# A change to a kernel

A Trainium2 kernel in raw Bass. Each change is traced through the code before it is run; then its result is given, and at the end why.

## The inputs

From the reference program:

~~~python
kernel_name = 'mk_vit_tower_d1_tok_img1024_r4_64fd41'
~~~

The reference program's inputs, by name, type and shape:

~~~text
x: float32 [4, 5, 128, 128]
L0_tok_W: float32 [320, 256]
L0_tok_gamma: float32 [256]
L0_attn_ln_w: float32 [256]
L0_attn_ln_b: float32 [256]
L0_attn_W_qkv: float32 [256, 768]
L0_attn_b_qkv: float32 [768]
L0_attn_W_proj: float32 [256, 256]
L0_attn_b_proj: float32 [256]
L0_ffn_router_w: float32 [256, 8]
L0_ffn_w_in: float32 [8, 256, 256]
L0_ffn_b_in: float32 [8, 256]
L0_ffn_w_out: float32 [8, 256, 256]
L0_ffn_b_out: float32 [8, 256]
~~~

## The kernel

This version passes the check below. Parts that the changes do not touch are left out, as marked.

~~~python
from contextlib import ExitStack
import concourse.bass as bass
from concourse import mybir
F32 = mybir.dt.float32
F32R = mybir.dt.float32r
BF16 = mybir.dt.bfloat16
U32 = mybir.dt.uint32
ALU = mybir.AluOpType
ACT = mybir.ActivationFunctionType
AX = mybir.AxisListType.X
P = 128
B, N, D, H, DH, E = 4, 256, 256, 16, 16, 8
NT = N // P
NC = D // P
KF = 107
NF = 3
EPS = 1e-5
SCALE = DH ** -0.5
Q_PIECE = [0, 0, 1, 1, 0, 2]
K_PIECE = [0, 1, 0, 1, 2, 0]
SLOTS = len(Q_PIECE)
MROW = SLOTS * DH
KSC = MROW + 3
G = 4
def build(nc, xT, w_tok, w_attn, w_in, w_out, columns, row_params, b_out, out):
    with ExitStack() as ctx:
        def sb(name, shape, dt=F32):
            return ctx.enter_context(nc.sbuf_tensor(name, shape, dt))
        def sem(name):
            return ctx.enter_context(nc.semaphore(name))
        bank = [ctx.enter_context(nc.psum_tensor(f"bank{i}", [P, 512], F32)) for i in range(8)]
        ps_s, ps_t, ps_l1 = bank[0:2], bank[2:4], bank[4:6]
        ps_l2, ps_x = bank[6], bank[7]
        cols = sb("cols", [P, P + E + 2 * NC + 4 + E * NC])
        at = [0]
        def columns_of(n):
            at[0] += n
            return cols[:, at[0] - n:at[0]]
        ident, iota, lnw, lnb, bqk = (columns_of(n) for n in (P, E, NC, NC, 4))
        bin_ = columns_of(E * NC).rearrange("p (e c) -> p e c", c=NC)
        rowp = sb("rowp", [P, 3 * D])
        gam, bv, bp = (rowp[:, i * D:(i + 1) * D] for i in range(3))
        bo = sb("bo", [E, D])
        nhalf = sb("nhalf", [P, NT])
        wt_hi, wt_lo = sb("wt_hi", [KF, NF, D], F32R), sb("wt_lo", [KF, NF, D], F32R)
        stage_a = sb("stage_a", [P, NC * (4 * P + 2 * D + E)])
        wa_raw = stage_a[:].rearrange("p (c n) -> p c n", c=NC)
        qk = stage_a[:, 0:4 * N].rearrange("p (m n) -> p m n", m=4)
        qk_r = stage_a[:, 4 * N:8 * N].rearrange("p (m n) -> p m n", m=4)
        wa_hi = sb("wa_hi", [P, NC, 4 * P + D + D + P], F32R)
        wa_lo = sb("wa_lo", [P, NC, 4 * P + D + D + P], F32R)
        OV, OP, OR = 4 * P, 4 * P + D, 4 * P + 2 * D
        stage_i = sb("stage_i", [P, E * NC * D])
        wi_raw = stage_i[:].rearrange("p (e c n) -> p e c n", e=E, c=NC)
        probs = stage_i[:].rearrange("p (h t n) -> p h t n", h=2 * G, t=NT)
        wi_hi = sb("wi_hi", [P, E, NC, D], F32R)
# ... lines 57 to 63 left out
        def part(a):
            used[0] += a * D
            return stage_o[:, used[0] - a * D:used[0]].rearrange("p (a n) -> p a n", a=a)
# ... lines 67 to 77 left out
        h0 = sb("h0", [P, NT, D])
        z = sb("z", [P, NT, D])
        zn = sb("zn", [P, NT, D])
        x2 = zn
        resid = [sb(f"resid{i}", [P, NT, D]) for i in range(2)]
        znT = sb("znT", [P, NC, N])
        znT_hi, znT_lo = sb("znT_hi", [P, NC, N], F32R), sb("znT_lo", [P, NC, N], F32R)
        piece = [sb(f"piece{i}", [P, 4, N], BF16) for i in range(3)]
        q_st = sb("q_st", [P, H, N], BF16)
        k_st = sb("k_st", [P, H, N], BF16)
        v_aug = sb("v_aug", [P, NT, H, 2 * DH])
        neg_max = sb("neg_max", [P, NT, H])
        m_row = sb("m_row", [H // 2, 3, N], BF16)
        m_rem = sb("m_rem", [H // 2, N])
        o_rs = sb("o_rs", [P, NT, H])
        oT_hi, oT_lo = sb("oT_hi", [P, NC, N], F32R), sb("oT_lo", [P, NC, N], F32R)
        x2T_hi, x2T_lo = ([sb(f"x2T_{n}{i}", [P, NC, N], F32R) for i in range(2)] for n in ("hi", "lo"))
        lg_max = sb("lg_max", [P, NT])
        ex = sb("ex", [P, NT, E])
        ex_sum = sb("ex_sum", [P, NT])
        ex_rs = sb("ex_rs", [P, NT])
        pr = sb("pr", [P, NT, E])
        top_p = sb("top_p", [P, NT, 8])
        top_i = sb("top_i", [P, NT, 8], U32)
        top_f = sb("top_f", [P, NT, 8])
        gate_a, gate_b = sb("gate_a", [P, NT, E]), sb("gate_b", [P, NT, E])
        gate = [sb(f"gate{i}", [P, NT, E]) for i in range(2)]
        g_hi, g_lo = ([sb(f"g_{n}{i}", [P, NC, N], F32R) for i in range(2)] for n in ("hi", "lo"))
        d_x = sem("d_x")
        d_wt, d_wa, d_wi, d_wo, d_out = sem("d_wt"), sem("d_wa"), sem("d_wi"), sem("d_wo"), sem("d_out")
        d_cols, d_rowp, d_bo = sem("d_cols"), sem("d_rowp"), sem("d_bo")
        d_stack = sem("d_stack")
        d_m = [sem(f"d_m{i}") for i in range(2)]
        dve_own, s_xlo, s_wt, s_wa = sem("dve_own"), sem("s_xlo"), sem("s_wt"), sem("s_wa")
        s_mv, s_zn, s_vaug, s_max, s_mrow, s_h1 = sem("s_mv"), sem("s_zn"), sem("s_vaug"), sem("s_max"), sem("s_mrow"), sem("s_h1")
        s_resid, s_on, s_otlo, s_x2, s_x2lo = sem("s_resid"), sem("s_on"), sem("s_otlo"), sem("s_x2"), sem("s_x2lo")
        s_lgmax, s_gate, s_gateT, s_accini, s_acc = sem("s_lgmax"), sem("s_gate"), sem("s_gateT"), sem("s_accini"), sem("s_acc")
        s_ones, s_wahi, s_wihi, s_wohi = sem("s_ones"), sem("s_wahi"), sem("s_wihi"), sem("s_wohi")
        s_tok, s_znTp, s_qkp, s_vp = sem("s_tok"), sem("s_znTp"), sem("s_qkp"), sem("s_vp")
        s_S, s_mT, s_ST, s_pv = sem("s_S"), sem("s_mT"), sem("s_ST"), sem("s_pv")
        s_oTp, s_onTp, s_proj, s_x2Tp = sem("s_oTp"), sem("s_onTp"), sem("s_proj"), sem("s_x2Tp")
        s_lgTp, s_lgp, s_gTp, s_bo = sem("s_lgTp"), sem("s_lgp"), sem("s_gTp"), sem("s_bo")
        s_l1, s_l2 = sem("s_l1"), sem("s_l2")
        s_znT, s_p0, s_qkf, s_exp = sem("s_znT"), sem("s_p0"), sem("s_qkf"), sem("s_exp")
        s_oT, s_othi, s_x2hi, s_lgT, s_ex = sem("s_oT"), sem("s_othi"), sem("s_x2hi"), sem("s_lgT"), sem("s_ex")
        s_gelu, s_ghi, s_weighted = sem("s_gelu"), sem("s_ghi"), sem("s_weighted")
        pool_own, s_rstd, s_znhi, s_znlo, s_wilo, s_wolo, s_nhalf, s_glo = (
            sem("pool_own"), sem("s_rstd"), sem("s_znhi"), sem("s_znlo"), sem("s_wilo"), sem("s_wolo"),
            sem("s_nhalf"), sem("s_glo"))
        s_rem, s_p1, s_p2 = ([sem(f"s_{n}{i}") for i in range(2)] for n in ("rem", "p1_", "p2_"))
        STACKED = 16 * 2 * SLOTS
        out_v = out.rearrange("b (t p) d -> b p t d", p=P)
        def half(bk, i):
            return bk[:, i * N:(i + 1) * N]
        def both(bk):
            return bk[:, :].rearrange("p (t n) -> p t n", n=N)
        def two(i):
            return slice(2 * i, 2 * i + 2)
        def ps_tok(b):
            return ps_l2 if b == 1 else ps_x
        def ps_qk(b, i):
            return {(0, 1): ps_l1[0], (1, 0): ps_l1[0], (1, 1): ps_l1[1]}.get((b, i), ps_x)
        def ps_v(b):
            return {0: ps_l1[1], 1: ps_l2}.get(b, ps_x)
        def ps_expert(b, e):
            return ps_x if b == B - 1 and e % 2 else ps_l2
        block = ctx.enter_context(nc.Block())
        @block.sync
        def _(sp):
            def load_x(b):
                if b >= 1:
                    sp.wait_ge(s_xlo, b)
                sp.dma_start(x_raw[:], xT[:, :, b * N:(b + 1) * N]).then_inc(d_x, 16)
            def stack(b):
                if b >= 1:
                    sp.wait_ge(s_ST, H * b)
                for i, (st, table) in enumerate(((q_st, Q_PIECE), (k_st, K_PIECE))):
                    for pc in range(3):
                        if pc == 0:
                            sp.wait_ge(s_p0, 2 * b + i + 1)
                        else:
                            sp.wait_ge((s_p1, s_p2)[pc - 1][i], b + 1)
                        for s in range(SLOTS):
                            if table[s] == pc:
                                dst = st[s * DH:(s + 1) * DH, :, :].rearrange("d (h m) n -> d h (m n)", m=2)
                                sp.dma_start(dst, piece[pc][:, two(i), :]).then_inc(d_stack, 16)
            def max_rows(b, hh):
                sp.wait_ge(s_mrow, 2 * b + hh + 1)
                for r in range(3):
                    sp.dma_start(q_st[MROW + r:MROW + r + 1, hh * 8:hh * 8 + 8, :],
                                 m_row[:, r, :]).then_inc(d_m[hh], 16)
            sp.dma_start(wt_raw, w_tok).then_inc(d_wt, 16)
            load_x(0)
            sp.dma_start(stage_a[:], w_attn).then_inc(d_wa, 16)
            sp.dma_start(stage_i[:], w_in).then_inc(d_wi, 16)
            load_x(1)
            sp.wait_ge(s_wt, 1)
            sp.dma_start(wo_raw, w_out).then_inc(d_wo, 16)
            load_x(2)
            stack(0)
            for t in range(B + 1):
                if t < B:
                    for hh in range(2):
                        max_rows(t, hh)
                if t + 3 < B:
                    load_x(t + 3)
                if t + 1 < B:
                    stack(t + 1)
                if t >= 1:
                    sp.wait_ge(s_acc, E * t)
                    sp.dma_start(out_v[t - 1], acc[(t - 1) % 2][:]).then_inc(d_out, 16)
            sp.wait_ge(d_out, 16 * B)
        @block.gpsimd
        def _(pool):
            n_own = [0]
            def link(ins):
                n_own[0] += 1
                ins.then_inc(pool_own, 1)
                pool.wait_ge(pool_own, n_own[0])
            def rsqrt(k):
                pool.wait_ge(s_mv, k + 1)
                link(pool.tensor_scalar(var_eps[:], mv[:, :, 1], EPS, None, ALU.add))
                pool.tensor_tensor(rstd[:], var_eps[:], nhalf[:], ALU.pow).then_inc(s_rstd, 1)
            def g_low(b, e):
                k = E * b + e
                pool.wait_ge(s_gelu, k + 1)
                pool.wait_ge(s_ghi, k + 1)
                if k >= 2:
                    pool.wait_ge(s_l2, k - 1)
                pool.tensor_tensor(g_lo[e % 2][:], g[e % 2][:], g_hi[e % 2][:].bitcast(F32), ALU.subtract).then_inc(s_glo, 1)
            def add_weighted(b, e):
                n_weighted[0] += 1
                pool.wait_ge(s_weighted, n_weighted[0])
                if e == 0:
                    pool.wait_ge(s_accini, b + 1)
                else:
                    pool.wait_ge(s_acc, E * b + e)
                pool.tensor_tensor(acc[b % 2][:], weighted[:], acc[b % 2][:], ALU.add).then_inc(s_acc, 1)
# ... lines 216 to 219 left out
            pool.wait_ge(s_ones, 1)
            pool.memset(k_st[MROW:KSC, :, :], 1.0).then_inc(s_ones, 1)
            pool.wait_ge(s_ones, 2)
            def wi_low(experts, last=False):
                ins = pool.tensor_tensor(wi_lo[:, experts], wi_raw[:, experts], wi_hi[:, experts].bitcast(F32), ALU.subtract)
                if last:
                    ins.then_inc(s_wilo, 1)
            def wo_low(experts, last=False):
                ins = pool.tensor_tensor(wo_lo[:, experts], wo_raw[:, experts], wo_hi[:, experts].bitcast(F32), ALU.subtract)
                if last:
                    ins.then_inc(s_wolo, 1)
# ... lines 231 to 265 left out
        def _(act):
            act.dma_start(cols[:], columns).then_inc(d_cols, 16)
            act.dma_start(rowp[:], row_params.partition_broadcast(P)).then_inc(d_rowp, 16)
            act.dma_start(bo[:], b_out).then_inc(d_bo, 16)
            def znT_out(b):
                act.wait_ge(s_znTp, b + 1)
                if b == 0:
                    act.wait_ge(d_cols, 16)
                if b >= 1:
                    act.wait_ge(s_znlo, b)
                    act.wait_ge(s_znhi, b)
                act.activation(znT[:, 0, :], half(ps_tok(b), 0), ACT.Identity, bias=lnb[:, 0:1], scale=lnw[:, 0:1])
                act.activation(znT[:, 1, :], half(ps_tok(b), 1), ACT.Identity, bias=lnb[:, 1:2],
                               scale=lnw[:, 1:2]).then_inc(s_znT, 1)
            def qk_out(b, i):
                act.wait_ge(s_qkp, 2 * b + i + 1)
                if b >= 1:
                    act.wait_ge(d_stack, STACKED * b)
                    act.wait_ge(s_rem[i], b)
                for m in range(2):
                    last = act.activation(piece[0][:, 2 * i + m, :], half(ps_qk(b, i), m), ACT.Identity,
                                          bias=bqk[:, 2 * i + m:2 * i + m + 1])
                last.then_inc(s_p0, 1)
                for m in range(2):
                    last = act.activation(qk[:, 2 * i + m, :], half(ps_qk(b, i), m), ACT.Identity,
                                          bias=bqk[:, 2 * i + m:2 * i + m + 1])
                last.then_inc(s_qkf, 1)
            def exp(b, h):
                act.wait_ge(s_ST, H * b + h + 1)
                if b == 0 and h == 0:
                    act.wait_ge(s_wilo, 1)
                if H * b + h >= 2 * G:
                    act.wait_ge(s_pv, (H * b + h - 2 * G) // G + 1)
                act.activation(probs[:, h % (2 * G), :, :], both(ps_t[h % 2]), ACT.Exp, scale=SCALE).then_inc(s_exp, 1)
            def o_out(b):
                act.wait_ge(s_pv, G * (b + 1))
                if b == 0:
                    act.wait_ge(s_wolo, 1)
                if b >= 1:
                    act.wait_ge(s_onTp, b)
                for i in range(2):
                    last = act.activation(oT[:, 2 * i:2 * i + 2, :], both(ps_s[i]), ACT.Copy)
                last.then_inc(s_oT, 1)
            def oT_high(b):
                act.wait_ge(s_onTp, b + 1)
                if b >= 1:
                    act.wait_ge(s_proj, b)
                act.activation(oT_hi[:], both(ps_s[0]), ACT.Copy).then_inc(s_othi, 1)
            def x2T_high(b):
                act.wait_ge(s_x2Tp, b + 1)
                if b >= 2:
                    act.wait_ge(s_l1, E * (b - 1))
                act.activation(x2T_hi[b % 2][:], both(ps_t[0]), ACT.Copy).then_inc(s_x2hi, 1)
            def logits(b):
                act.wait_ge(s_lgTp, b + 1)
                if b >= 1:
                    act.wait_ge(s_lgp, b)
                act.activation(lgT, ps_t[1][0:E, 0:N], ACT.Copy).then_inc(s_lgT, 1)
            def logits_exp(b):
                act.wait_ge(s_lgmax, b + 1)
                for tt in range(NT):
                    last = act.activation(ex[:, tt, :], ps_t[0][:, tt * E:(tt + 1) * E], ACT.Exp, bias=lg_max[:, tt:tt + 1])
                last.then_inc(s_ex, 1)
            def gelu(b, e):
                k = E * b + e
                act.wait_ge(s_l1, k + 1)
                if k >= 2:
                    act.wait_ge(s_glo, k - 1)
                for hc in range(NC):
                    last = act.activation(g[e % 2][:, hc, :], half(ps_l1[e % 2], hc), ACT.Gelu_apprx_tanh,
                                          bias=bin_[:, e, hc:hc + 1])
                last.then_inc(s_gelu, 1)
                act.wait_ge(s_gelu, k + 1)
                if k >= 2:
                    act.wait_ge(s_l2, k - 1)
                act.activation(g_hi[e % 2][:], g[e % 2][:], ACT.Copy).then_inc(s_ghi, 1)
            def weigh(b, e):
                act.wait_ge(s_l2, E * b + e + 1)
                if e == 0:
                    act.wait_ge(s_gate, b + 1)
                if b > 0 or e > 0:
                    act.wait_ge(s_acc, E * b + e)
                for tt in range(NT):
                    last = act.activation(weighted[:, tt, :], half(ps_expert(b, e), tt), ACT.Copy,
                                          scale=gate[b % 2][:, tt, e:e + 1])
                last.then_inc(s_weighted, 1)
            act.wait_ge(d_wa, 16)
            act.activation(wa_hi[:, :, 0:OR + E], wa_raw, ACT.Copy).then_inc(s_wahi, 1)
            act.wait_ge(d_wi, 16)
            act.activation(wi_hi[:], wi_raw, ACT.Copy).then_inc(s_wihi, 1)
            znT_out(0)
            act.wait_ge(d_wo, 16)
            act.activation(wo_hi[:], wo_raw, ACT.Copy).then_inc(s_wohi, 1)
            qk_out(0, 0)
            qk_out(0, 1)
            for t in range(B + 1):
                now, front, moe = t < B, 1 <= t < B - 1, t >= 1
                if t == 0:
                    znT_out(1)
                    qk_out(1, 0)
                if moe:
                    gelu(t - 1, 0)
                if t >= 2:
                    weigh(t - 2, 7)
                if moe:
                    gelu(t - 1, 1)
                    weigh(t - 1, 0)
                    gelu(t - 1, 2)
                    weigh(t - 1, 1)
                    gelu(t - 1, 3)
                if now:
                    for h in range(H):
                        exp(t, h)
                        if t == 0 and h == 5:
                            qk_out(1, 1)
                if now:
                    o_out(t)
                if moe:
                    gelu(t - 1, 4)
                if front:
                    znT_out(t + 1)
                if now:
                    oT_high(t)
                if moe:
                    gelu(t - 1, 5)
                if front:
                    qk_out(t + 1, 0)
                if moe:
                    gelu(t - 1, 6)
                if front:
                    qk_out(t + 1, 1)
                if now:
                    x2T_high(t)
# ... lines 399 to 404 left out
        def _(dve):
            n_own = [0]
            def link(ins):
                n_own[0] += 1
                ins.then_inc(dve_own, 1)
                dve.wait_ge(dve_own, n_own[0])
            def moments(src, k, meanwhile=None):
                for tt in range(NT):
                    ins = dve.bn_stats(stats[:, tt, :], src[:, tt, :])
                link(ins)
                if k >= 1:
                    dve.wait_ge(s_rstd, k)
                for tt in range(NT):
                    ins = dve.bn_aggr(mv[:, tt, :], stats[:, tt, :])
                ins.then_inc(s_mv, 1)
                if meanwhile:
                    meanwhile()
                dve.wait_ge(s_rstd, k + 1)
            def normed(dst, src):
                for tt in range(NT):
                    ins = dve.tensor_scalar(dst[:, tt, :], src[:, tt, :], mv[:, tt, 0:1], rstd[:, tt:tt + 1],
                                            ALU.subtract, ALU.mult)
                return ins
            def split_x(b):
                dve.wait_ge(d_x, 16 * (b + 1))
                if b >= 1:
                    dve.wait_ge(s_tok, b)
                link(dve.tensor_copy(x_hi[:], x_raw[:]))
                dve.tensor_tensor(x_lo[:], x_raw[:], x_hi[:].bitcast(F32), ALU.subtract).then_inc(s_xlo, 1)
            def wa_low(cols_, chunk):
                dve.wait_ge(s_wahi, 1)
                dve.tensor_tensor(wa_lo[:, chunk, cols_], wa_raw[:, chunk, cols_], wa_hi[:, chunk, cols_].bitcast(F32),
                                  ALU.subtract).then_inc(s_wa, 1)
            def first_norm(b, meanwhile=None):
                dve.wait_ge(s_tok, b + 1)
                tok = both(ps_tok(b))
                moments(tok, ln_index(b, 0), meanwhile)
                link(normed(z, tok))
                if b == 0:
                    dve.wait_ge(d_rowp, 16)
                for tt in range(NT):
                    ins = dve.tensor_tensor(h0[:, tt, :], z[:, tt, :], gam, ALU.mult)
                link(ins)
            def later_norms(b, meanwhile=(None, None)):
                moments(h0, ln_index(b, 1), meanwhile[0])
                link(normed(z, h0))
                moments(z, ln_index(b, 2), meanwhile[1])
                if b >= 1:
                    dve.wait_ge(s_znTp, b)
                if b >= 2:
                    dve.wait_ge(s_x2Tp, b - 1)
                normed(zn, z).then_inc(s_zn, 1)
            def residual(b):
                dve.wait_ge(s_zn, b + 1)
                link(dve.tensor_tensor(z[:], z[:], h0[:], ALU.add))
                for tt in range(NT):
                    ins = dve.tensor_tensor(resid[b % 2][:, tt, :], z[:, tt, :], bp, ALU.add)
                ins.then_inc(s_resid, 1)
                dve.wait_ge(s_resid, b + 1)
            def zn_split(b):
                dve.wait_ge(s_znT, b + 1)
                if b >= 1:
                    dve.wait_ge(s_vp, b)
                dve.tensor_copy(znT_hi[:], znT[:]).then_inc(s_znhi, 1)
                dve.wait_ge(s_znhi, b + 1)
                dve.tensor_tensor(znT_lo[:], znT[:], znT_hi[:].bitcast(F32), ALU.subtract).then_inc(s_znlo, 1)
            def pieces(b, i):
                dve.wait_ge(s_p0, 2 * b + i + 1)
# ... lines 473 to 475 left out
                dve.tensor_tensor(qk_r[:, two(i), :], qk[:, two(i), :], piece[0][:, two(i), :],
                                  ALU.subtract).then_inc(s_rem[i], 1)
                dve.wait_ge(s_rem[i], b + 1)
                if b >= 1:
# ... lines 480 to 482 left out
                dve.tensor_tensor(piece[2][:, two(i), :], qk_r[:, two(i), :], piece[1][:, two(i), :],
                                  ALU.subtract).then_inc(s_p2[i], 1)
            def v_out(b):
                dve.wait_ge(s_vp, b + 1)
                if b == 0:
                    dve.wait_ge(s_ones, 2)
                    dve.wait_ge(d_rowp, 16)
                if b >= 1:
                    dve.wait_ge(s_pv, G * b)
                for tt in range(NT):
                    ins = dve.tensor_tensor(v_aug[:, tt, :, 0:DH],
                                            half(ps_v(b), tt).rearrange("p (h d) -> p h d", d=DH),
                                            bv.rearrange("p (h d) -> p h d", d=DH), ALU.add)
                ins.then_inc(s_vaug, 1)
            def head_max(b, h):
                dve.wait_ge(s_S, H * b + h + 1)
                if h == 0 and b >= 1:
                    dve.wait_ge(s_mT, 2 * b)
                dve.tensor_reduce(neg_max[:, :, h], both(ps_s[h % 2]), AX, ALU.max, negate=True).then_inc(s_max, 1)
            def max_pieces(b, hh):
                k = 2 * b + hh
                dve.wait_ge(s_mT, k + 1)
                if k >= 1:
                    dve.wait_ge(d_m[(k - 1) % 2], 48 * ((k - 1) // 2 + 1))
                src = ps_x[0:H // 2, 0:N]
                link(dve.tensor_copy(m_row[:, 0, :], src))
                link(dve.tensor_tensor(m_rem[:], src, m_row[:, 0, :], ALU.subtract))
                link(dve.tensor_copy(m_row[:, 1, :], m_rem[:]))
                dve.tensor_tensor(m_row[:, 2, :], m_rem[:], m_row[:, 1, :], ALU.subtract).then_inc(s_mrow, 1)
            def add_expert(b, e):
                k = E * b + e
                dve.wait_ge(s_l2, k + 1)
                a = acc[b % 2]
                if e == 0:
                    dve.wait_ge(s_accini, b + 1)
                else:
                    dve.wait_ge(s_acc, k)
                for tt in range(NT):
                    ins = dve.scalar_tensor_tensor(out=a[:, tt, :], in0=half(ps_expert(b, e), tt), scalar=gate[b % 2][:, tt, e:e + 1],
                                                   in1=a[:, tt, :], op0=ALU.mult, op1=ALU.add)
                ins.then_inc(s_acc, 1)
            def normalise(b):
                dve.wait_ge(s_oTp, b + 1)
                heads = [ps_t[tt][:, :].rearrange("p (h d) -> p h d", d=2 * DH) for tt in range(NT)]
                for tt in range(NT):
                    ins = dve.reciprocal(o_rs[:, tt, :], heads[tt][:, :, DH])
                link(ins)
                for tt in range(NT):
                    ins = dve.tensor_tensor(o_n[:, tt, :].rearrange("p (h d) -> p h d", d=DH), heads[tt][:, :, 0:DH],
                                            o_rs[:, tt, :].unsqueeze(2).to_broadcast([P, H, DH]), ALU.mult)
                ins.then_inc(s_on, 1)
            def oT_low(b):
                dve.wait_ge(s_othi, b + 1)
                dve.tensor_tensor(oT_lo[:], both(ps_s[0]), oT_hi[:].bitcast(F32), ALU.subtract).then_inc(s_otlo, 1)
            def attn_out(b, meanwhile):
                h1 = acc[b % 2]
                dve.wait_ge(s_proj, b + 1)
                if b >= 2:
                    dve.wait_ge(d_out, 16 * (b - 1))
                dve.tensor_tensor(h1[:], both(ps_s[1]), resid[b % 2][:], ALU.add).then_inc(s_h1, 1)
                dve.wait_ge(s_h1, b + 1)
                moments(h1, ln_index(b, 3), meanwhile)
                dve.wait_ge(s_znTp, min(b + 2, B))
                if b >= 1:
                    dve.wait_ge(s_x2Tp, b)
                normed(x2, h1).then_inc(s_x2, 1)
            def x2T_low(b):
                dve.wait_ge(s_x2hi, b + 1)
                dve.tensor_tensor(x2T_lo[b % 2][:], both(ps_t[0]), x2T_hi[b % 2][:].bitcast(F32),
                                  ALU.subtract).then_inc(s_x2lo, 1)
            def logits_max(b):
                dve.wait_ge(s_lgp, b + 1)
                lg = ps_t[0][:, 0:NT * E].rearrange("p (t e) -> p t e", e=E)
                dve.tensor_reduce(lg_max[:], lg, AX, ALU.max, negate=True).then_inc(s_lgmax, 1)
            def gates(b):
                dve.wait_ge(s_ex, b + 1)
# ... lines 559 to 564 left out
                for tt in range(NT):
                    ins = dve.max_index(top_i[:, tt, :], top_p[:, tt, :], pr[:, tt, :])
                link(ins)
                link(dve.tensor_copy(top_f[:], top_i[:]))
                if b == 0:
                    dve.wait_ge(d_cols, 16)
                for tt in range(NT):
                    for i, dst in enumerate((gate_a, gate_b)):
                        ins = dve.tensor_scalar(dst[:, tt, :], iota, top_f[:, tt, i:i + 1], top_p[:, tt, i:i + 1],
                                                ALU.is_equal, ALU.mult)
                link(ins)
                dve.tensor_tensor(gate[b % 2][:], gate_a[:], gate_b[:], ALU.add).then_inc(s_gate, 1)
            def gates_transposed(b):
                dve.wait_ge(s_gTp, b + 1)
                dve.tensor_copy(gateT, ps_t[1][0:E, 0:N]).then_inc(s_gateT, 1)
            def first_acc(b):
                dve.wait_ge(s_bo, b + 1)
                dve.tensor_tensor(acc[b % 2][:], both(ps_t[0]), acc[b % 2][:], ALU.add).then_inc(s_accini, 1)
            dve.wait_ge(d_wt, 16)
            link(dve.tensor_copy(wt_hi[:], wt_raw[:]))
            dve.tensor_tensor(wt_lo[:], wt_raw[:], wt_hi[:].bitcast(F32), ALU.subtract).then_inc(s_wt, 1)
            split_x(0)
            link(dve.memset(wa_hi[:, :, OR + E:OR + P].bitcast(F32), 0.0))
            link(dve.memset(wa_lo[:, :, OR + E:OR + P].bitcast(F32), 0.0))
            first_norm(0, lambda: wa_low(slice(0, OV), slice(0, 1)))
            later_norms(0, (lambda: wa_low(slice(0, OV), slice(1, 2)), lambda: split_x(1)))
            residual(0)
            wa_low(slice(OV, OR + E), slice(0, NC))
            zn_split(0)
            first_norm(1)
            pieces(0, 0)
            pieces(0, 1)
            v_out(0)
            later_norms(1)
            for t in range(B + 1):
                now, front, moe = t < B, 1 <= t < B - 1, t >= 1
                def heads(h, t=t):
                    if t < B and (t != 1 or h >= 8):
                        head_max(t, h)
                        head_max(t, h + 1)
                heads(0)
                heads(2)
                if moe:
                    gates_transposed(t - 1)
                heads(4)
                if moe:
                    first_acc(t - 1)
                heads(6)
                heads(8)
                if now:
                    max_pieces(t, 0)
                heads(10)
                heads(12)
                if t == 0:
                    zn_split(1)
                heads(14)
                if now:
                    max_pieces(t, 1)
                if moe:
                    add_expert(t - 1, 2)
                if front:
                    first_norm(t + 1)
                    later_norms(t + 1)
                    residual(t + 1)
                if t == 0:
                    residual(1)
                    pieces(1, 0)
                    pieces(1, 1)
                if t + 2 < B:
                    split_x(t + 2)
# ... lines 635 to 646 left out
                if now:
                    attn_out(t, (lambda b=t + 1: pieces(b, 0)) if front else
                             (lambda: (head_max(1, 0), head_max(1, 1))) if t == 0 else None)
                if t == 0:
                    head_max(1, 2)
                    head_max(1, 3)
                if moe:
                    add_expert(t - 1, 5)
# ... lines 655 to 675 left out
        def _(pe):
            def product(o, pairs):
                for i, (w, x) in enumerate(pairs):
                    mm = pe.matmul(o, w, x, start=(i == 0), stop=(i == len(pairs) - 1))
                return mm
            def three(w_hi, w_lo, x_hi_, x_lo_):
                return [(w_hi, x_hi_), (w_lo, x_hi_), (w_hi, x_lo_)]
            def tok(b):
                pe.wait_ge(s_xlo, b + 1)
                if b == 0:
                    pe.wait_ge(s_wt, 1)
                if b >= 2:
                    pe.wait_ge(s_mrow, 2 * b)
                for tt in range(NT):
                    c = slice(tt * P, (tt + 1) * P)
                    mm = product(half(ps_tok(b), tt), [
                        pr for f in range(NF)
                        for pr in three(x_hi[:, f, c], x_lo[:, f, c], wt_hi[:, f, :], wt_lo[:, f, :])])
                mm.then_inc(s_tok, 1)
            def zn_transposes(b):
                pe.wait_ge(s_zn, b + 1)
                if b == 0:
                    pe.wait_ge(d_cols, 16)
                for c in range(NC):
                    for tt in range(NT):
                        mm = pe.transpose(ps_tok(b)[:, c * N + tt * P:c * N + (tt + 1) * P],
                                          zn[:, tt, c * P:(c + 1) * P], ident)
                mm.then_inc(s_znTp, 1)
            def qk_product(b, i):
# ... lines 705 to 711 left out
                elif b == 1:
                    pe.wait_ge(s_vaug, 1)
                elif b >= 2:
                    pe.wait_ge(s_qkf, 2 * b + 1)
# ... lines 716 to 721 left out
            def v_product(b):
                if b == 0:
                    pe.wait_ge(s_wa, 3)
                if b >= 2:
                    pe.wait_ge(s_qkf, 2 * b + 2)
                for tt in range(NT):
                    t_ = slice(tt * P, (tt + 1) * P)
                    mm = product(half(ps_v(b), tt), [
                        pr for c in range(NC)
                        for pr in three(znT_hi[:, c, t_], znT_lo[:, c, t_], wa_hi[:, c, OV:OP], wa_lo[:, c, OV:OP])])
                mm.then_inc(s_vp, 1)
            def scores(b, h):
                if h == 0:
                    pe.wait_ge(d_stack, STACKED * (b + 1))
                    if b >= 1:
                        pe.wait_ge(s_h1, b)
                if H * b + h >= 2:
                    pe.wait_ge(s_max, H * b + h - 1)
                for tt in range(NT):
                    mm = pe.matmul(half(ps_s[h % 2], tt), q_st[0:MROW, h, tt * P:(tt + 1) * P],
                                   k_st[0:MROW, h, :], start=True, stop=True)
                mm.then_inc(s_S, 1)
            def max_transposes(b, hh):
                pe.wait_ge(s_max, H * b + 8 * hh + 8)
                if hh == 0 and b == 0:
                    pe.wait_ge(s_qkf, 1)
                elif hh == 0 and b >= 2:
                    pe.wait_ge(s_vaug, b + 1)
                else:
                    pe.wait_ge(s_mrow, 2 * b + hh)
                for tt in range(NT):
                    mm = pe.transpose(ps_x[0:H // 2, tt * P:(tt + 1) * P], neg_max[:, tt, 8 * hh:8 * hh + 8], ident)
                mm.then_inc(s_mT, 1)
            def scores_t(b, h):
                if h % 8 == 0:
                    pe.wait_ge(d_m[h // 8], 48 * (b + 1))
                if h == 0 and b == 0:
                    pe.wait_ge(s_ones, 2)
                if h == 0 and b >= 1:
                    pe.wait_ge(s_accini, b)
                if H * b + h >= 2:
                    pe.wait_ge(s_exp, H * b + h - 1)
                for tt in range(NT):
                    mm = pe.matmul(half(ps_t[h % 2], tt), k_st[0:KSC, h, tt * P:(tt + 1) * P],
                                   q_st[0:KSC, h, :], start=True, stop=True)
                mm.then_inc(s_ST, 1)
            def pv(b, gr):
                pe.wait_ge(s_exp, H * b + G * (gr + 1))
                if gr == 0:
                    pe.wait_ge(s_vaug, b + 1)
                    pe.wait_ge(s_max, H * (b + 1))
                for tt in range(NT):
                    for j in range(G):
                        h = G * gr + j
                        mm = pe.matmul(ps_s[gr // 2][32 * j:32 * j + 32, (gr % 2) * N:(gr % 2 + 1) * N],
                                       v_aug[:, tt, h, :], probs[:, h % (2 * G), tt, :],
                                       start=(tt == 0), stop=(tt == NT - 1))
                mm.then_inc(s_pv, 1)
            def o_transposes(b):
                pe.wait_ge(s_oT, b + 1)
                pe.wait_ge(s_exp, H * (b + 1))
                for tt in range(NT):
                    for gr in range(G):
                        mm = pe.transpose(ps_t[tt][:, gr * P:(gr + 1) * P], oT[:, gr, tt * P:(tt + 1) * P], ident)
                mm.then_inc(s_oTp, 1)
            def on_transposes(b):
                pe.wait_ge(s_on, b + 1)
                for c in range(NC):
                    for tt in range(NT):
                        mm = pe.transpose(ps_s[0][:, c * N + tt * P:c * N + (tt + 1) * P],
                                          o_n[:, tt, c * P:(c + 1) * P], ident)
                mm.then_inc(s_onTp, 1)
            def projection(b):
                pe.wait_ge(s_othi, b + 1)
                pe.wait_ge(s_otlo, b + 1)
                for tt in range(NT):
                    t_ = slice(tt * P, (tt + 1) * P)
                    mm = product(half(ps_s[1], tt), [
                        pr for c in range(NC)
                        for pr in three(oT_hi[:, c, t_], oT_lo[:, c, t_], wa_hi[:, c, OP:OR], wa_lo[:, c, OP:OR])])
                mm.then_inc(s_proj, 1)
            def x2_transposes(b):
                pe.wait_ge(s_x2, b + 1)
                for c in range(NC):
                    for tt in range(NT):
                        mm = pe.transpose(ps_t[0][:, c * N + tt * P:c * N + (tt + 1) * P],
                                          x2[:, tt, c * P:(c + 1) * P], ident)
                mm.then_inc(s_x2Tp, 1)
            def router(b):
                pe.wait_ge(s_x2hi, b + 1)
                pe.wait_ge(s_x2lo, b + 1)
                rt = slice(OR, OR + P)
                product(ps_t[1][:, 0:N], [
                    pr for c in range(NC)
                    for pr in three(wa_hi[:, c, rt], wa_lo[:, c, rt], x2T_hi[b % 2][:, c, :], x2T_lo[b % 2][:, c, :])
                ]).then_inc(s_lgTp, 1)
            def logits_transposes(b):
                pe.wait_ge(s_lgT, b + 1)
                for tt in range(NT):
                    mm = pe.transpose(ps_t[0][:, tt * E:(tt + 1) * E], lgT[:, tt * P:(tt + 1) * P], ident[0:E, 0:E])
                mm.then_inc(s_lgp, 1)
            def gate_transposes(b):
                pe.wait_ge(s_gate, b + 1)
                for tt in range(NT):
                    mm = pe.transpose(ps_t[1][0:E, tt * P:(tt + 1) * P], gate[b % 2][:, tt, :], ident)
                mm.then_inc(s_gTp, 1)
            def b_out_product(b):
                pe.wait_ge(s_gateT, b + 1)
                if b == 0:
                    pe.wait_ge(d_bo, 16)
                for tt in range(NT):
                    mm = pe.matmul(half(ps_t[0], tt), gateT[:, tt * P:(tt + 1) * P], bo[:], start=True, stop=True)
                mm.then_inc(s_bo, 1)
            def layer1(b, e):
                k = E * b + e
                if k == 0:
                    pe.wait_ge(s_wilo, 1)
                if k < 2:
                    pe.wait_ge(s_qkf, 3 + k)
                if k >= 2:
                    pe.wait_ge(s_gelu, k - 1)
                for hc in range(NC):
                    hs = slice(hc * P, (hc + 1) * P)
                    mm = product(half(ps_l1[e % 2], hc), [
                        pr for c in range(NC)
                        for pr in three(wi_hi[:, e, c, hs], wi_lo[:, e, c, hs],
                                        x2T_hi[b % 2][:, c, :], x2T_lo[b % 2][:, c, :])])
                mm.then_inc(s_l1, 1)
            def layer2(b, e):
                k = E * b + e
                pe.wait_ge(s_ghi, k + 1)
                if k == 0:
                    pe.wait_ge(s_wolo, 1)
                    pe.wait_ge(s_vaug, 2)
                pending = k - 2 if b == B - 1 and e >= 2 else k - 1
                if pending >= 0:
                    if pending % E in BY_POOL and not (pending // E == B - 1 and pending % E == 7):
                        pe.wait_ge(s_weighted, weighted_before(pending) + 1)
                    else:
                        pe.wait_ge(s_acc, pending + 1)
                for tt in range(NT):
                    t_ = slice(tt * P, (tt + 1) * P)
                    for i, (hc, w) in enumerate([(hc, w) for w in (wo_hi, wo_lo) for hc in range(NC)]):
                        pe.matmul(half(ps_expert(b, e), tt), g_hi[e % 2][:, hc, t_], w[:, e, hc, :], start=(i == 0), stop=False)
                    pe.wait_ge(s_glo, k + 1)
                    for hc in range(NC):
                        mm = pe.matmul(half(ps_expert(b, e), tt), g_lo[e % 2][:, hc, t_], wo_hi[:, e, hc, :],
                                       start=False, stop=(hc == NC - 1))
                mm.then_inc(s_l2, 1)
            tok(0)
            zn_transposes(0)
            tok(1)
            qk_product(0, 0)
            qk_product(0, 1)
            v_product(0)
            for t in range(B + 1):
                now, front, moe = t < B, 1 <= t < B - 1, t >= 1
                def heads(h, t=t):
                    if t < B and (t != 1 or h >= 8):
                        scores(t, h)
                        scores(t, h + 1)
                heads(0)
                if t == 0:
                    zn_transposes(1)
                if moe:
                    layer1(t - 1, 0)
                heads(2)
                if moe:
                    layer1(t - 1, 1)
                    gate_transposes(t - 1)
                heads(4)
                if moe:
                    layer2(t - 1, 0)
                    b_out_product(t - 1)
                heads(6)
                if moe:
                    layer1(t - 1, 2)
                heads(8)
                if now:
                    max_transposes(t, 0)
                heads(10)
                if moe:
                    layer2(t - 1, 1)
                heads(12)
                heads(14)
                if t == 0:
                    qk_product(1, 0)
                if moe:
                    layer1(t - 1, 3)
                if now:
                    max_transposes(t, 1)
                if now:
                    scores_t(t, 0)
# ... lines 915 to 919 left out
                if now:
                    for h in range(2, H):
                        scores_t(t, h)
                        if h % G == G - 1 and h >= 2 * G - 1:
                            pv(t, h // G - 1)
                        if t == 0 and h == 4:
                            qk_product(1, 1)
                        if t == 0 and h == 10:
                            v_product(1)
                        if moe and h in (3, 9):
                            layer1(t - 1, 4 + h // 6)
                    pv(t, G - 1)
                if moe and not now:
                    layer1(t - 1, 4)
                if moe:
                    layer2(t - 1, 3)
                if moe and not now:
                    layer1(t - 1, 5)
                if now:
# ... lines 939 to 983 left out
BY_POOL = (0, 1, 7)
def weighted_before(k):
    return sum(j % E in BY_POOL for j in range(k))
def ln_index(b, i):
    if i < 3:
        return i if b == 0 else 3 + 4 * (b - 1) + i
    return 3 + 4 * b + (3 if b + 1 < B else 0)
def kernel(x, L0_tok_W, L0_tok_gamma, L0_attn_ln_w, L0_attn_ln_b, L0_attn_W_qkv, L0_attn_b_qkv,
# ... lines 992 to 998 left out
    def chunks(a):
        padded = np.zeros((KF * NF, a.shape[1]), a.dtype)
        padded[:320] = a
        return padded.reshape(NF, KF, -1).transpose(1, 0, 2)
    def rows(a):
        return a.reshape(NC, P, -1).transpose(1, 0, 2)
# ... lines 1005 to 1007 left out
    arrays = {
# ... lines 1009 to 1014 left out
        "columns": np.concatenate([
            np.eye(P, dtype=f32), np.tile(np.arange(E, dtype=f32), (P, 1)),
# ... lines 1017 to 1023 left out
    ins, args = {}, []
    for name, a in arrays.items():
        ins[name + "_dram"] = np.ascontiguousarray(a)
        args.append(nc.dram_tensor(name + "_dram", a.shape, mybir.dt.from_np(a.dtype), kind="ExternalInput").ap())
    args.append(nc.dram_tensor("out_dram", (B, N, D), F32, kind="ExternalOutput").ap())
# ... lines 1029 to 1032 left out
~~~

## The check

Each version is built for the chip and then run in the instruction-level simulator with its race detector on. The run must end, and the outputs must be finite and agree with the reference within bounds. A version can fail by a data race, a semaphore race, a deadlock, NaN or inf, wrong values, a read of memory that it has not written, or a refusal by the build. The simulator fills memory that was never written with NaN and refuses most reads of bytes that still belong to an earlier tile.

## Change 1, to the kernel above

~~~diff
--- before.py
+++ after.py
@@ -41,6 +41,7 @@
         rowp = sb("rowp", [P, 3 * D])
         gam, bv, bp = (rowp[:, i * D:(i + 1) * D] for i in range(3))
         bo = sb("bo", [E, D])
+        ident_b = sb("ident_b", [P, P], BF16)
         nhalf = sb("nhalf", [P, NT])
         wt_hi, wt_lo = sb("wt_hi", [KF, NF, D], F32R), sb("wt_lo", [KF, NF, D], F32R)
         stage_a = sb("stage_a", [P, NC * (4 * P + 2 * D + E)])
@@ -87,8 +88,9 @@
         k_st = sb("k_st", [P, H, N], BF16)
         v_aug = sb("v_aug", [P, NT, H, 2 * DH])
         neg_max = sb("neg_max", [P, NT, H])
-        m_row = sb("m_row", [H // 2, 3, N], BF16)
-        m_rem = sb("m_rem", [H // 2, N])
+        m_piece = [sb(f"m_piece{i}", [P, NT, 3, H // 2], BF16) for i in range(2)]
+        m_rem = sb("m_rem", [P, NT, H // 2])
+        m_row = sb("m_row", [3 * H // 2, N], BF16)
         o_rs = sb("o_rs", [P, NT, H])
         oT_hi, oT_lo = sb("oT_hi", [P, NC, N], F32R), sb("oT_lo", [P, NC, N], F32R)
         x2T_hi, x2T_lo = ([sb(f"x2T_{n}{i}", [P, NC, N], F32R) for i in range(2)] for n in ("hi", "lo"))
@@ -109,7 +111,7 @@
         d_stack = sem("d_stack")
         d_m = [sem(f"d_m{i}") for i in range(2)]
         dve_own, s_xlo, s_wt, s_wa = sem("dve_own"), sem("s_xlo"), sem("s_wt"), sem("s_wa")
-        s_mv, s_zn, s_vaug, s_max, s_mrow, s_h1 = sem("s_mv"), sem("s_zn"), sem("s_vaug"), sem("s_max"), sem("s_mrow"), sem("s_h1")
+        s_mv, s_zn, s_vaug, s_max, s_mp, s_h1 = sem("s_mv"), sem("s_zn"), sem("s_vaug"), sem("s_max"), sem("s_mp"), sem("s_h1")
         s_resid, s_on, s_otlo, s_x2, s_x2lo = sem("s_resid"), sem("s_on"), sem("s_otlo"), sem("s_x2"), sem("s_x2lo")
         s_lgmax, s_gate, s_gateT, s_accini, s_acc = sem("s_lgmax"), sem("s_gate"), sem("s_gateT"), sem("s_accini"), sem("s_acc")
         s_ones, s_wahi, s_wihi, s_wohi = sem("s_ones"), sem("s_wahi"), sem("s_wihi"), sem("s_wohi")
@@ -120,6 +122,7 @@
         s_l1, s_l2 = sem("s_l1"), sem("s_l2")
         s_znT, s_p0, s_qkf, s_exp = sem("s_znT"), sem("s_p0"), sem("s_qkf"), sem("s_exp")
         s_oT, s_othi, s_x2hi, s_lgT, s_ex = sem("s_oT"), sem("s_othi"), sem("s_x2hi"), sem("s_lgT"), sem("s_ex")
+        s_mrow, s_identb = sem("s_mrow"), sem("s_identb")
         s_gelu, s_ghi, s_weighted = sem("s_gelu"), sem("s_ghi"), sem("s_weighted")
         pool_own, s_rstd, s_znhi, s_znlo, s_wilo, s_wolo, s_nhalf, s_glo = (
             sem("pool_own"), sem("s_rstd"), sem("s_znhi"), sem("s_znlo"), sem("s_wilo"), sem("s_wolo"),
@@ -163,9 +166,7 @@
                                 sp.dma_start(dst, piece[pc][:, two(i), :]).then_inc(d_stack, 16)
             def max_rows(b, hh):
                 sp.wait_ge(s_mrow, 2 * b + hh + 1)
-                for r in range(3):
-                    sp.dma_start(q_st[MROW + r:MROW + r + 1, hh * 8:hh * 8 + 8, :],
-                                 m_row[:, r, :]).then_inc(d_m[hh], 16)
+                sp.dma_start(q_st[MROW:KSC, hh * 8:hh * 8 + 8, :], m_row[:]).then_inc(d_m[hh], 16)
             sp.dma_start(wt_raw, w_tok).then_inc(d_wt, 16)
             load_x(0)
             sp.dma_start(stage_a[:], w_attn).then_inc(d_wa, 16)
@@ -290,6 +291,12 @@
                     last = act.activation(qk[:, 2 * i + m, :], half(ps_qk(b, i), m), ACT.Identity,
                                           bias=bqk[:, 2 * i + m:2 * i + m + 1])
                 last.then_inc(s_qkf, 1)
+            def max_rows_out(b, hh):
+                k = 2 * b + hh
+                act.wait_ge(s_mT, k + 1)
+                if k >= 1:
+                    act.wait_ge(d_m[(k - 1) % 2], 16 * ((k - 1) // 2 + 1))
+                act.activation(m_row[:], ps_x[0:3 * H // 2, 0:N], ACT.Copy).then_inc(s_mrow, 1)
             def exp(b, h):
                 act.wait_ge(s_ST, H * b + h + 1)
                 if b == 0 and h == 0:
@@ -353,6 +360,8 @@
             act.activation(wa_hi[:, :, 0:OR + E], wa_raw, ACT.Copy).then_inc(s_wahi, 1)
             act.wait_ge(d_wi, 16)
             act.activation(wi_hi[:], wi_raw, ACT.Copy).then_inc(s_wihi, 1)
+            act.wait_ge(d_cols, 16)
+            act.activation(ident_b[:], ident, ACT.Copy).then_inc(s_identb, 1)
             znT_out(0)
             act.wait_ge(d_wo, 16)
             act.activation(wo_hi[:], wo_raw, ACT.Copy).then_inc(s_wohi, 1)
@@ -362,7 +371,6 @@
                 now, front, moe = t < B, 1 <= t < B - 1, t >= 1
                 if t == 0:
                     znT_out(1)
-                    qk_out(1, 0)
                 if moe:
                     gelu(t - 1, 0)
                 if t >= 2:
@@ -370,9 +378,16 @@
                 if moe:
                     gelu(t - 1, 1)
                     weigh(t - 1, 0)
+                if now:
+                    max_rows_out(t, 0)
+                if moe:
                     gelu(t - 1, 2)
                     weigh(t - 1, 1)
                     gelu(t - 1, 3)
+                if t == 0:
+                    qk_out(1, 0)
+                if now:
+                    max_rows_out(t, 1)
                 if now:
                     for h in range(H):
                         exp(t, h)
@@ -496,19 +511,24 @@
                 ins.then_inc(s_vaug, 1)
             def head_max(b, h):
                 dve.wait_ge(s_S, H * b + h + 1)
-                if h == 0 and b >= 1:
-                    dve.wait_ge(s_mT, 2 * b)
                 dve.tensor_reduce(neg_max[:, :, h], both(ps_s[h % 2]), AX, ALU.max, negate=True).then_inc(s_max, 1)
-            def max_pieces(b, hh):
+            def max_piece(b, hh, i):
                 k = 2 * b + hh
-                dve.wait_ge(s_mT, k + 1)
-                if k >= 1:
-                    dve.wait_ge(d_m[(k - 1) % 2], 48 * ((k - 1) // 2 + 1))
-                src = ps_x[0:H // 2, 0:N]
-                link(dve.tensor_copy(m_row[:, 0, :], src))
-                link(dve.tensor_tensor(m_rem[:], src, m_row[:, 0, :], ALU.subtract))
-                link(dve.tensor_copy(m_row[:, 1, :], m_rem[:]))
-                dve.tensor_tensor(m_row[:, 2, :], m_rem[:], m_row[:, 1, :], ALU.subtract).then_inc(s_mrow, 1)
+                whole, pc = neg_max[:, :, 8 * hh:8 * hh + 8], m_piece[hh]
+                if i == 0:
+                    dve.wait_ge(s_max, H * b + 8 * hh + 8)
+                    if b >= 1:
+                        dve.wait_ge(s_mT, k - 1)
+                    ins = dve.tensor_copy(pc[:, :, 0, :], whole)
+                else:
+                    dve.wait_ge(s_mp, 4 * k + i)
+                if i == 1:
+                    ins = dve.tensor_tensor(m_rem[:], whole, pc[:, :, 0, :], ALU.subtract)
+                if i == 2:
+                    ins = dve.tensor_copy(pc[:, :, 1, :], m_rem[:])
+                if i == 3:
+                    ins = dve.tensor_tensor(pc[:, :, 2, :], m_rem[:], pc[:, :, 1, :], ALU.subtract)
+                ins.then_inc(s_mp, 1)
             def add_expert(b, e):
                 k = E * b + e
                 dve.wait_ge(s_l2, k + 1)
@@ -599,7 +619,9 @@
             for t in range(B + 1):
                 now, front, moe = t < B, 1 <= t < B - 1, t >= 1
                 def heads(h, t=t):
-                    if t < B and (t != 1 or h >= 8):
+                    if t == 1:
+                        h = h + 8 if h < 8 else H
+                    if t < B and h < H:
                         head_max(t, h)
                         head_max(t, h + 1)
                 heads(0)
@@ -610,16 +632,18 @@
                 if moe:
                     first_acc(t - 1)
                 heads(6)
-                heads(8)
-                if now:
-                    max_pieces(t, 0)
-                heads(10)
+                for i in range(4):
+                    if now:
+                        max_piece(t, 0, i)
+                    if t < B and t != 1:
+                        head_max(t, 8 + i)
                 heads(12)
                 if t == 0:
                     zn_split(1)
                 heads(14)
                 if now:
-                    max_pieces(t, 1)
+                    for i in range(4):
+                        max_piece(t, 1, i)
                 if moe:
                     add_expert(t - 1, 2)
                 if front:
@@ -742,7 +766,9 @@
                                    k_st[0:MROW, h, :], start=True, stop=True)
                 mm.then_inc(s_S, 1)
             def max_transposes(b, hh):
-                pe.wait_ge(s_max, H * b + 8 * hh + 8)
+                pe.wait_ge(s_mp, 4 * (2 * b + hh + 1))
+                if b + hh == 0:
+                    pe.wait_ge(s_identb, 1)
                 if hh == 0 and b == 0:
                     pe.wait_ge(s_qkf, 1)
                 elif hh == 0 and b >= 2:
@@ -750,11 +776,13 @@
                 else:
                     pe.wait_ge(s_mrow, 2 * b + hh)
                 for tt in range(NT):
-                    mm = pe.transpose(ps_x[0:H // 2, tt * P:(tt + 1) * P], neg_max[:, tt, 8 * hh:8 * hh + 8], ident)
+                    mm = pe.matmul(ps_x[0:3 * H // 2, tt * P:(tt + 1) * P],
+                                   m_piece[hh][:, tt, :, :].rearrange("p r h -> p (r h)"), ident_b[:],
+                                   start=True, stop=True)
                 mm.then_inc(s_mT, 1)
             def scores_t(b, h):
                 if h % 8 == 0:
-                    pe.wait_ge(d_m[h // 8], 48 * (b + 1))
+                    pe.wait_ge(d_m[h // 8], 16 * (b + 1))
                 if h == 0 and b == 0:
                     pe.wait_ge(s_ones, 2)
                 if h == 0 and b >= 1:
@@ -877,7 +905,9 @@
             for t in range(B + 1):
                 now, front, moe = t < B, 1 <= t < B - 1, t >= 1
                 def heads(h, t=t):
-                    if t < B and (t != 1 or h >= 8):
+                    if t == 1:
+                        h = h + 8 if h < 8 else H
+                    if t < B and h < H:
                         scores(t, h)
                         scores(t, h + 1)
                 heads(0)
@@ -897,9 +927,9 @@
                 if moe:
                     layer1(t - 1, 2)
                 heads(8)
+                heads(10)
                 if now:
                     max_transposes(t, 0)
-                heads(10)
                 if moe:
                     layer2(t - 1, 1)
                 heads(12)
~~~

### Trace

1. The hunks, in order.
- `ident_b` [P,P] BF16 is added.
- `m_row` becomes [24,256] BF16; `m_piece` (2 × [P,2,3,8] BF16) is added; `m_rem` becomes [P,2,8].
- `s_mrow` moves to another declaration line; `s_mp` and `s_identb` are new.
- `max_rows` issues one DMA instead of three, so `d_m` counts 16 per half.
- ScalarE gains `max_rows_out`, writes `ident_b`, and runs `qk_out(1,0)` later.
- `head_max` loses its `s_mT` wait; `max_pieces` becomes `max_piece(b,hh,i)`, working on `neg_max` before the transposition.
- In both `heads`, t=1 is remapped; VectorE interleaves pieces with heads 8 to 11.
- `max_transposes` becomes a bf16 matmul into `ps_x[0:24]`, issued after `heads(10)`.
- `scores_t` waits 16(b+1) on `d_m`.

2. Space. Old `m_row` plus `m_rem`: 1536 + 1024 = 2560 B per partition. New: `ident_b` 256, `m_piece` 192, `m_rem` 64, `m_row` 512, together 1024 B. SBUF use falls.

3. Is the new matmul legal and right? The stationary operand is `m_piece[hh][:, tt, :, :]` as [128,24], contiguous; the moving one is `ident_b` [128,128]; both are bf16. The output is fp32, ps_x[0:24, tt*128:+128], in one bank. Element (r*8+h, token) is piece r of head h at that token, one value times 1.0, hence exact. Both tt use `start=True` in one bank. The Trainium skill (PSUM) says this clears bits, not data, and neither product accumulates over several matmuls, so the first half survives.

4. ScalarE copies ps_x[0:24,0:256] to `m_row` BF16; the values already are bf16, so nothing is rounded. The DMA goes from [24,256] to `q_st[96:99, 8 heads, 256]`. Do the unequal shapes pair up? Flattened, source partition r*8+h meets partition 96+r, head h. `stack` already pairs [16,8,512] with [128,2,256] by the same flat order, and its destination keeps partitions in dim 0, as this one does. The rows agree with the old r loop.

5. `ident_b`: ScalarE waits `d_cols` 16, writes, and increments `s_identb`. PE waits 1 at b+hh=0, before its first read; later reads follow on the same queue. The `cols` DMA heads ScalarE's own list, so that wait can be met.

6. `max_piece` dependencies, k=0: i=0 waits `s_max` 8; i=1 waits `s_mp` 1, i=2 waits 2, i=3 waits 3. So pc0 is complete before its read, `m_rem` before i=2, and pc1 before i=3. For k=1, i=1 waits 5, which covers the k=0 i=3 read of `m_rem`. For k=7 the waits are 29, 30, 31, and PE waits 32. Only VectorE increments `s_mp`.

7. May a piece be overwritten while PE reads it? `m_piece[hh]` at k was last read by transposition k-2, whose count is k-1. The line `dve.wait_ge(s_mT, k - 1)` gives 1 at k=2 and 6 at k=7. Exactly sufficient.

8. The removed `s_mT` wait in `head_max` guarded PE's read of `neg_max`. PE no longer reads it. The readers are now i=0 and i=1 on VectorE; the i=2 wait at 4k+2 shows both complete before any next-batch `head_max`. Heads 8 to 11, written among the pieces of half 0, are other elements than 0:8.

9. `m_row` reuse: at k=1 ScalarE waits `d_m[0]` 16, at k=2 `d_m[1]` 16, at k=3 `d_m[0]` 32, at k=7 `d_m[0]` 64. Each half issues one DMA per batch, and its successor on the same semaphore is issued only after those waits. Could PE's wait for 16 be met by mixed increments? The second DMA on `d_m[0]` needs `s_mrow` 3, hence `max_transposes(1,0)`, which follows all of `scores_t(0,*)` on PE. No mixing.

10. Does the max-row DMA overwrite `q_st` rows 96 to 98 while `scores_t(b-1)` reads them? SP passed `stack(b)` first, with `sp.wait_ge(s_ST, H * b)`. Ordered.

11. `ps_x` changes hands: its max-row reader is now ScalarE. `max_transposes(0,0)` waits `s_qkf` 1, so `qk_out(0,0)` has read. (0,1) waits `s_mrow` 1, (1,0) waits 2, (1,1) waits 3; (2,0) waits `s_vaug` 3, after VectorE's read of V. `tok(2)` waits `s_mrow` 4 and `tok(3)` waits 6, now ScalarE's increments, exactly the new reader. The last batch's odd experts use `ps_x` at t=4; `scores_t(3,8)` waited for the DMA that follows `s_mrow` 8. No bank overlap is left.

12. Head remap at t=1: `heads(0,2,4,6)` give 8/9, 10/11, 12/13, 14/15, and `heads(8..14)` give H, so nothing. PE and VectorE match. `scores(1,8)` waits `s_max` 23, which heads 0 to 6 supply; some of those calls are left out and unchanged. VectorE's loop skips `head_max` by `t != 1`. At t=4 both guards exclude everything.

13. Deadlock at t=0? PE issues scores 8 to 11 before `max_transposes(0,0)`. VectorE runs piece 0, head 8, piece 1, head 9, piece 2, head 10, piece 3, head 11. Scores 11 needs `s_max` 10, met by head 9; the transposition needs `s_mp` 4, met after head 10, whose scores are already issued. ScalarE does `znT_out(1)`, rows (0,0), `qk_out(1,0)`, rows (0,1); PE does transposition (0,0), `qk_product(1,0)`, transposition (0,1). The orders agree. Zn transposition 1 comes after `heads(0)`, and VectorE's `zn_split(1)` comes before head 14. Part of `qk_product` is left out, and its order on PE is unchanged.

14. Deadlock at t=1? ScalarE: gelu 0, gelu 1, weigh 0, rows (1,0), gelu 2, weigh 1, gelu 3, rows (1,1). PE: layer1 0, layer1 1, layer2 0, layer1 2, transposition (1,0), layer2 1, layer1 3, transposition (1,1). Each ScalarE wait meets a PE instruction already reachable; transposition (1,1) needs `s_mrow` 3 from rows (1,0).

15. `tok(2)` now waits behind ScalarE, whose weigh 1 needs `s_acc` 1 from GpSimd and gelu 3 needs `s_glo` 2. Could GpSimd stand at `rsqrt` for `first_norm(2)` before issuing them? Its program is partly left out, yet VectorE runs `add_expert(0,2)` before `first_norm(2)`. That waits `s_l2` 3 and `s_acc` 2, so in the passing version GpSimd had to do low parts 0 to 2 and weighted adds 0 and 1 before that `rsqrt`. The new chain asks for no more. At t=2 and 3 the orders repeat: weigh(t-2,7) stands before weigh(t-1,0), as layer2(t-1,0) needs, and rows follow.

16. Values: the three bf16 pieces of -max have the same rounding steps as before, done before instead of after an exact transposition. Rows 96 to 98 of `q_st` (`MROW:KSC`) still meet ones in `k_st`.

17. Weighing up: no fault follows from the printed lines. The riskiest new access is ScalarE's read of `ps_x` against PE's next write, closed by `pe.wait_ge(s_mrow, 2 * b + hh)` and `tok`'s `s_mrow` wait; next is `m_piece` reuse, closed by `dve.wait_ge(s_mT, k - 1)`. The forecast is a pass.

Verdict before the run: it passes the check (chance of passing: 90 in 100).

### Result

The version passed the check.

## Why change 1 passed

A near version deadlocked:

~~~text
DeadlockException: Deadlock detected!
simulate(): machine quiescent with 13 timeline(s) still parked — deadlock:
  Core 0: DVE waits for PE, PE waits for DVE.
  Core 0: DVE is stuck at I-1168 (TensorReduce, kernel.py:514): s_S (Sem140) is 10 and must be >= 11. PE I-1936 (Matmult, kernel.py:765) would add 1, but comes 4 instructions after I-1931, where PE is stuck; 53 more instructions would add to it.
  Core 0: PE is stuck at I-1931 (EventSemaphore, just before kernel.py:779): s_mp (Sem120) is 3 and must be >= 4. DVE I-1170 (TensorTensor, kernel.py:530) would add 1, but comes 1 instruction after I-1168, where DVE is stuck; 28 more instructions would add to it.
[cut]
~~~

From that version to this one:

~~~diff
--- before.py
+++ after.py
@@ -928,7 +928,7 @@
                     layer1(t - 1, 2)
                 heads(8)
+                heads(10)
                 if now:
                     max_transposes(t, 0)
-                heads(10)
                 if moe:
                     layer2(t - 1, 1)
~~~

The easiest break is the interleaving at t=0. VectorE now issues piece 0, head 8, piece 1, head 9, piece 2, head 10, piece 3, head 11, while PE's `max_transposes(0, 0)` waits for all four pieces through `pe.wait_ge(s_mp, 4 * (2 * b + hh + 1))`, that is `s_mp` 4.

Piece 3 stands behind `head_max(0, 10)`, which waits for `s_S` 11. PE must therefore issue `scores(0, 10)` before that wait. The line `heads(10)` placed ahead of `max_transposes(t, 0)` does this. Scores 10 and 11 need `s_max` 9 and 10, which heads 8 and 9 supply, so nothing turns back on PE.

In the near version `heads(10)` followed the transposition. The message shows that cycle: DVE at TensorReduce I-1168 with `s_S` 10 of 11, the missing Matmult I-1936 4 instructions after I-1931, where PE is stuck with `s_mp` 3 of 4, and the missing TensorTensor I-1170 behind I-1168.

The deciding rule comes from the code and the message: each engine meets its waits in program order, so two engines must not each hold the other's needed increment behind their own wait. The old `max_pieces` had no such cycle, since of VectorE's increments the transposition at t=0 waited only for `s_max` 8, which heads 0 to 7 supply; its other wait, `s_qkf` 1, is on ScalarE.

The trace in hindsight. The forecast was right. Step 13 decided it: it followed scores 11 to `s_max` 10 and the transposition to `s_mp` 4, and noted that the scores for head 10 are already issued by then. The near run confirms that this order is what matters.

Step 12 relied on left-out VectorE calls for heads 4 to 6 of batch 1, and step 15 inferred GpSimd's order from VectorE's waits. The completed run settles both doubts for deadlock in the simulator. Behaviour on a chip is not run.

To carry over. When a producer's steps are interleaved with other work that itself waits on the consumer engine, check that the consumer issues everything those interleaved items need before it waits for the last step.
